# A change to a kernel

A Trainium2 kernel in raw Bass. Each change is traced through the code before it is run; then its result is given, and at the end why.

## The inputs

From the reference program:

~~~python
kernel_name = 'mk_decoder_postln_d1_seqx_r8_2a3434'
~~~

The reference program's inputs, by name, type and shape:

~~~text
x: float32 [4, 256, 256]
ctx_2048: float32 [4, 512, 256]
mask_BxS2_bk0: bool [4, 512]
L0_attn_Wq: float32 [2048, 256]
L0_attn_Wk: float32 [2048, 256]
L0_attn_Wv: float32 [2048, 256]
L0_attn_Wg: float32 [2048, 256]
L0_attn_Wo: float32 [256, 2048]
L0_attn_Ws1: float32 [16, 256]
L0_attn_Ws2: float32 [1024, 16]
L0_attn_bs2: float32 [1024]
L0_attn_g_norm_weight: float32 [128]
L0_ffn_router_weight: float32 [256]
L0_ffn_router_bias: float32 [1]
L0_ffn_w1: float32 [256, 1024]
L0_ffn_b1: float32 [1024]
L0_ffn_w2: float32 [1024, 256]
L0_ffn_b2: float32 [256]
~~~

## The kernel

This version passes the check below. Parts that the changes do not touch are left out, as marked.

~~~python
import numpy as np
import concourse.bass as bass
from concourse import mybir
from contextlib import ExitStack
F32 = mybir.dt.float32
F32R = mybir.dt.float32r
U8 = mybir.dt.uint8
I32 = mybir.dt.int32
ALU = mybir.AluOpType
ACT = mybir.ActivationFunctionType
AX = mybir.AxisListType.X
B, T, D = 4, 256, 256
H, DK, M, R = 16, 128, 64, 16
S2 = 512
DFF = 1024
P = 128
KT = D // P
TT = T // P
PAIRS = H // 2
UNITS = PAIRS * B
MT = S2 // P
FT = DFF // P
CLAMP = 32.0
EPS = 1e-5
NEG = -1e30
C_COS, C_SIN, C_TRI, C_ID, C_ONECOL, C_HALF, C_END = 0, 256, 512, 896, 1024, 1025, 1033
V_GN, V_B1, V_RW, V_RB, V_B2, V_END = 0, 1, 9, 265, 266, 522
W_TILE = 8 * DK
W_Q, W_K, W_VG = slice(0, 2 * DK), slice(2 * DK, 4 * DK), slice(4 * DK, 8 * DK)
W_S, W_END = KT * W_TILE, KT * W_TILE + 2 * M
def decoder_layer(nc, x_tok, x_feat, w_pairs, wo_pairs, ws1, consts, vectors, ctx_feat, ctx_tok,
                  mask, w1, w2, out):
    ctx = ExitStack()
    with ctx:
        def sb(name, shape, dt=F32):
            return ctx.enter_context(nc.sbuf_tensor(name, shape, dt))
        def sem(name):
            return ctx.enter_context(nc.semaphore(name))
        con = sb("con", [P, C_END])
# ... lines 40 to 47 left out
        s1 = sb("s1", [P, B * T], F32R)
# ... lines 49 to 66 left out
        at = sb("at", [P, 2, 384])
# ... lines 68 to 83 left out
        mneg = sb("mneg", [P, B, S2])
# ... lines 85 to 102 left out
        rprod = sb("rprod", [P, TT, D])
        rz, rt, rw = (sb(n, [P, B, TT]) for n in ("rz", "rt", "rw"))
        hT = w1raw[:, :, :].rearrange("p k (f t) -> p (k f) t", t=T)
        hTh, hTl = (a[:, :, :].rearrange("p k (f t) -> p (k f) t", t=T) for a in (xh, xl))
        x2h, x2l = (s1[:, n * KT * T:(n + 1) * KT * T].rearrange("p (k t) -> p k t", t=T) for n in range(2))
        w2s = rot[:, 0:FT * D].rearrange("p (f d) -> p f d", d=D)
        w2h, w2l = sb("w2h", [P, FT, D], F32R), sb("w2l", [P, FT, D], F32R)
        ps = ctx.enter_context(nc.psum_tensor("ps", [P, 8, 512], F32))
        ps_q, ps_k, ps_s = ps[:, 0, :], ps[:, 1, :], ps[:, 0, :]
        ps_vg = ps[:, 2:4, :]
        ps_aw = ps[:, 4:6, 0:384]
        ps_state = ps[:, 4, 384:512]
        ps_p, ps_ok, ps_qet = ps[:, 6, 0:256], ps[:, 6, 256:512], ps[:, 6, 0:256]
        ps_ogt = ps[:, 7, :]
        ld_con, ld_vec, ld_xf, ld_xt, ld_ws1 = (sem("ld_" + n) for n in ("con", "vec", "xf", "xt", "ws1"))
        ld_w, ld_wo = sem("ld_w"), sem("ld_wo")
        ld_wq0, ld_ws0, ld_wv0 = sem("ld_wq0"), sem("ld_ws0"), (sem("ld_wv00"), sem("ld_wv01"))
        ld_x1, ld_xr, ld_mask, ld_cos = (sem("ld_" + n) for n in ("x1", "xr", "mask", "cos"))
        wq_hi, wk_hi, wv_hi, ws_hi, wo_scaled, wo_hi = (
            sem(n) for n in ("wq_hi", "wk_hi", "wv_hi", "ws_hi", "wo_scaled", "wo_hi"))
        w_q, w_k, w_vg, w_s, w_wo = (sem("w_" + n) for n in ("q", "k", "vg", "s", "wo"))
        gn_ok, x0_hi, x1_hi, x0_ok, x1_ok, xr_hi, xr_ok = (
            sem(n) for n in ("gn_ok", "x0_hi", "x1_hi", "x0_ok", "x1_ok", "xr_hi", "xr_ok"))
        wv1_hi, wv1_ok, warm = sem("wv1_hi"), sem("wv1_ok"), sem("warm")
        ws1_hi, ws1_ok, s1_mm, s1_hi, s1_ok = (sem(n) for n in ("ws1_hi", "ws1_ok", "s1_mm", "s1_hi", "s1_ok"))
        ve_qsin, ve_qr = sem("ve_qsin"), sem("ve_qr")
        pe_q, pe_k, pe_s, pe_vg, pe_a, pe_p, pe_okt, pe_qet, pe_w2, pe_o, pe_ogt, pe_wo, pe_state = (
            sem("pe_" + n) for n in ("q", "k", "s", "vg", "a", "p", "okt", "qet", "w2", "o", "ogt", "wo", "state"))
        ac_swq, ac_swk, ac_at, ac_ogh, ac_es, ac_exp, ac_val, ac_th, ac_sq, ac_zq, ac_state = (
            sem("ac_" + n) for n in ("swq", "swk", "at", "ogh", "es", "exp", "val", "th", "sq", "zq", "state"))
        ve_ss, ve_at, ve_og, ve_qcos, ve_kcos, ve_ok, ve_mx, ve_qet, ve_ogl, ve_cum, ve_sc = (
            sem("ve_" + n) for n in ("ss", "at", "og", "qcos", "kcos", "ok", "mx", "qet", "ogl", "cum", "sc"))
        ve_gate, ve_enz, ve_wt, ve_acc = (sem("ve_" + n) for n in ("gate", "enz", "wt", "acc"))
        po_rstd, po_qsin, po_ksin, po_qr, po_kr = (
            sem("po_" + n) for n in ("rstd", "qsin", "ksin", "qr", "kr"))
        ld_tail, ld_w2 = sem("ld_tail"), sem("ld_w2")
        stored = sem("stored")
        w1_hi, w1_ok, mask_ok, mval_ok, valid_ok = (
            sem(n) for n in ("w1_hi", "w1_ok", "mask_ok", "mval_ok", "valid_ok"))
        t_bn1, t_mv1, t_var1, t_root1, t_x1, t_x1T, t_x1Ts = (
            sem("t_" + n) for n in ("bn1", "mv1", "var1", "root1", "x1", "x1T", "x1Ts"))
        t_sc, t_max, t_nmax, t_prob = (sem("t_" + n) for n in ("sc", "max", "nmax", "prob"))
        t_pT, t_pTs = sem("t_pT"), (sem("t_pTs0"), sem("t_pTs1"))
        t_pinv, t_pval, t_r, t_x2p, t_bn2, t_mv2, t_var2, t_root2, t_x2 = (
            sem("t_" + n) for n in ("pinv", "pval", "r", "x2p", "bn2", "mv2", "var2", "root2", "x2"))
        t_x2T, t_x2h, t_x2l, t_rprod, t_rz, t_rt, t_rw = (sem("t_" + n) for n in ("x2T", "x2h", "x2l", "rprod", "rz", "rt", "rw"))
        t_h, t_gelu = sem("t_h"), sem("t_gelu")
        t_hh = sem("t_hh")
        t_hl = [sem(f"t_hl{j}") for j in range(FT // 2)]
        w2_hi, w2_ok = sem("w2_hi"), sem("w2_ok")
        t_y, t_yb, t_x3, t_bn3, t_mv3, t_var3, t_root3, t_out = (
            sem("t_" + n) for n in ("y", "yb", "x3", "bn3", "mv3", "var3", "root3", "out"))
        ws1_raw = sc[:, 0:256].rearrange("p (k c) -> p k c", k=KT)
        ws1h, ws1l = ogh[:, 0:2, :], ogl[:, 0:2, :]
        raw_tiles = wraw[:, 0:W_S].rearrange("p (k c) -> p k c", k=KT)
        xraw = ctxf[:, 0:2, :, :].rearrange("p b k s -> p (b k s)").rearrange("p (k t) -> p k t", k=KT)
        S1_CHUNKS = ((6, slice(0, T)), (7, slice(T, 2 * T)), (6, slice(2 * T, 4 * T)))
        def after(eng, semaphore, count):
            if count > 0:
                eng.wait_ge(semaphore, count)
        SCORE_BANK, TURN_BANK, H_BANK = (1, 0), (1, 4), (3, 7, 2, 6)
        OUT_PARTS = [(b, slice(0, TT)) for b in range(B - 1)] + [(B - 1, slice(tt, tt + 1)) for tt in range(TT)]
        LAST = UNITS - 1
        WARM = 12
        def y_bank(u):
            return {LAST - 1: 7, LAST: 4}.get(u, 6)
        def o_bank(u, h):
            return 2 if h == 0 else 6 if u == LAST else 7
        def out_tile(u, h, tt):
            return ps[:, o_bank(u, h), tt * P:(tt + 1) * P]
        with nc.Block() as block:
            @block.sync
            def _(sp):
                by_tile = w_pairs[0][:, 0:W_S].rearrange("p (k c) -> p k c", k=KT)
                sp.dma_start(xraw[:, :, 0:T], x_feat[:, :, 0:T]).then_inc(ld_xf, 16)
                sp.dma_start(raw_tiles[:, :, W_Q], by_tile[:, :, W_Q]).then_inc(ld_wq0, 16)
                sp.dma_start(raw_tiles[:, :, W_K], by_tile[:, :, W_K]).then_inc(ld_w, 16)
                sp.dma_start(ws1_raw, ws1).then_inc(ld_ws1, 16)
                sp.dma_start(con[:, C_COS:C_TRI], consts[:, C_COS:C_TRI]).then_inc(ld_cos, 16)
                for k in range(KT):
                    sp.dma_start(raw_tiles[:, k, W_VG], by_tile[:, k, W_VG]).then_inc(ld_wv0[k], 16)
                sp.dma_start(wraw[:, W_S:W_END], w_pairs[0][:, W_S:W_END]).then_inc(ld_ws0, 16)
                sp.dma_start(con[:, C_TRI:C_END], consts[:, C_TRI:C_END]).then_inc(ld_con, 16)
                sp.dma_start(xraw[:, :, T:2 * T], x_feat[:, :, T:2 * T]).then_inc(ld_x1, 16)
                sp.dma_start(xraw[:, :, 2 * T:B * T], x_feat[:, :, 2 * T:B * T]).then_inc(ld_xr, 16)
# ... lines 188 to 214 left out
            def _(pe):
                def passes(o, pairs, first=True, last=True):
                    ops = [x for (ah, al, bh, bl) in pairs for x in ((ah, bh), (ah, bl), (al, bh))]
                    for n, (a, b) in enumerate(ops):
                        mm = pe.matmul(o, a, b, start=first and n == 0, stop=last and n == len(ops) - 1)
                    return mm
                def project(o, n, b, m):
                    cols, f = slice(b * T, (b + 1) * T), slice(m * P, (m + 1) * P)
                    return passes(o[:, (m % 2) * T:(m % 2 + 1) * T], [(wh[:, k, f], wl[:, k, f], xh[:, k, cols], xl[:, k, cols]) for k in range(KT)])
                def project_q(n):
                    p, b = divmod(n, B)
                    after(pe, ve_sc, n)
                    if b == 0:
                        pe.wait_ge(w_q, p + 1)
                    project(ps_q, n, b, 0)
                    project(ps_q, n, b, 1).then_inc(pe_q, 1)
                def project_k(n):
                    p, b = divmod(n, B)
                    after(pe, ve_kcos, n)
                    after(pe, ac_swk, 2 * n)
                    if b == 0:
                        pe.wait_ge(w_k, p + 1)
                    project(ps_k, n, b, 2)
                    project(ps_k, n, b, 3).then_inc(pe_k, 1)
                def project_vg(n, tt):
                    p, b = divmod(n, B)
                    after(pe, ac_val, TT * (n - 1) + tt + 1)
                    after(pe, ac_th, TT * (n - 1) + tt + 1)
                    after(pe, ve_gate, TT * (n - 1) + tt + 1)
                    if tt == 0:
                        after(pe, ve_og, n - 1)
                        after(pe, ac_sq, n - 1)
                    if b == 0:
                        pe.wait_ge(w_vg, p + 1)
                    t = slice((b * TT + tt) * P, (b * TT + tt + 1) * P)
                    for k in range(KT):
                        if n == 0 and k == 1:
                            pe.wait_ge(wv1_ok, 1)
                        mm = passes(ps_vg[:, tt, :], [(xh[:, k, t], xl[:, k, t], wh[:, k, W_VG], wl[:, k, W_VG])], k == 0, k == KT - 1)
                    mm.then_inc(pe_vg, 1)
                def slots(n):
                    p, b = divmod(n, B)
                    pe.wait_ge(ve_qcos, n + 1)
                    if n == 0:
                        pe.wait_ge(ve_qsin, 2)
                    else:
                        pe.wait_ge(ac_swq, n)
                    if b == 0:
                        pe.wait_ge(w_s, p + 1)
                    for tt in range(TT):
                        t = slice((b * TT + tt) * P, (b * TT + tt + 1) * P)
                        pe.matmul(ps_s[:, tt * P:(tt + 1) * P], s1[:, t], ws2[:, :], start=True, stop=True)
                    mm = pe.matmul(ps_s[:, T:2 * T], ws2[:, :], s1[:, b * T:(b + 1) * T], start=True, stop=True)
                    mm.then_inc(pe_s, 1)
                def scores(u):
                    after(pe, ve_wt, 2 * u)
                    if u == 0:
                        pe.wait_ge(ve_qr, 1)
                    else:
                        pe.wait_ge(po_qr, u)
                    for h in range(2):
                        pe.wait_ge(po_kr, 2 * u + h + 1)
                        a = h * T
                        pe.matmul(ps_aw[:, h, 0:T], kr[:, a:a + P], qr[:, a:a + T], start=True, stop=True)
                        pe.matmul(ps_aw[:, h, T:T + P], kr[:, a + P:a + T], qr[:, a + P:a + T], start=True, stop=True).then_inc(pe_a, 1)
                def slot_scores(u):
                    b = u % B
                    after(pe, ve_qet, u)
                    after(pe, ve_acc, u - 1)
                    pe.wait_ge(ac_es, u + 1)
                    pe.wait_ge(ve_at, 2 * u + 2)
                    heads = [slice(h * M, (h + 1) * M) for h in range(2)]
                    for h, m in enumerate(heads):
                        pe.matmul(ps_p[m, 0:T], es[:, b % 2, m], at[:, h, 0:T], start=True, stop=False)
                    for h, m in enumerate(heads):
                        mm = pe.matmul(ps_p[m, P:T], es[:, b % 2, P + h * M:P + (h + 1) * M], at[:, h, T:T + P], start=False, stop=True)
                    mm.then_inc(pe_p, 1)
                def carried_state(u):
                    b = u % B
                    after(pe, ac_state, u)
                    pe.wait_ge(ac_val, TT * u + 1)
                    for h in range(2):
                        m = slice(h * M, (h + 1) * M)
                        mm = pe.matmul(ps_state[m, :], es[:, b % 2, m], val[:, b % 2, 0, h * DK:(h + 1) * DK], start=True, stop=True)
                    mm.then_inc(pe_state, 1)
                def turn_scores(u):
                    pe.wait_ge(ve_ok, u + 1)
                    for tt in range(TT):
                        mm = pe.transpose(ps_ok[:, tt * P:(tt + 1) * P], okT[:, tt * P:(tt + 1) * P], ident)
                    mm.then_inc(pe_okt, 1)
                def turn_probs(u):
                    pe.wait_ge(ac_exp, u + 1)
                    for tt in range(TT):
                        mm = pe.transpose(ps_qet[:, tt * P:(tt + 1) * P], ee[:, tt, :], ident)
                    mm.then_inc(pe_qet, 1)
                def token_weights(u):
                    b = u % B
                    pe.wait_ge(ve_qet, u + 1)
                    pe.wait_ge(ac_state, u + 1)
                    for h in range(2):
                        m = slice(h * M, (h + 1) * M)
                        e = es[m, b % 2, T:2 * T]
                        pe.matmul(ps_aw[:, h, 0:P], e[:, 0:P], qeT[m, 0:P], start=True, stop=True)
                        pe.matmul(ps_aw[:, h, T:T + P], e[:, P:T], qeT[m, P:T], start=True, stop=True).then_inc(pe_w2, 1)
# ... lines 319 to 340 left out
                def turn_outputs(u):
                    pe.wait_ge(ve_og, u + 1)
                    if u == LAST:
                        pe.wait_ge(ve_acc, LAST)
                    for g in range(4):
                        mm = pe.transpose(ps_ogt[:, g * P:(g + 1) * P], og[:, g, :], ident)
                    mm.then_inc(pe_ogt, 1)
# ... lines 348 to 359 left out
                def slot_inner(c):
                    bank, t = S1_CHUNKS[c]
                    passes(ps[:, bank, 0:t.stop - t.start], [(ws1h[:, k, :], ws1l[:, k, :], xh[:, k, t], xl[:, k, t]) for k in range(KT)]).then_inc(s1_mm, 1)
                pe.wait_ge(warm, 1)
                for _ in range(WARM):
# ... lines 365 to 367 left out
                project_k(0)
                pe.wait_ge(ws1_ok, 1)
                slot_inner(0)
                for tt in range(TT):
                    project_vg(0, tt)
                pe.wait_ge(s1_ok, 2)
                slots(0)
                scores(0)
# ... lines 376 to 410 left out
                def readout(b):
                    for tt in range(TT):
                        pe.wait_ge(t_pTs[tt], b + 1)
                        if tt == 0:
                            after(pe, t_x2p, b)
                        for m in range(MT):
                            mm = pe.matmul(ps[:, 5, tt * D:(tt + 1) * D], probT[:, tt, m, :], ctxt[:, b, m, :], start=(m == 0), stop=(m == MT - 1))
                    mm.then_inc(t_r, 1)
                def turn_x2(b):
                    pe.wait_ge(t_x2, b + 1)
                    for k in range(KT):
                        for tt in range(TT):
                            mm = pe.transpose(ps[:, 6, (k * TT + tt) * P:(k * TT + tt + 1) * P], acc[:, b * TT + tt, k * P:(k + 1) * P], ident)
                    mm.then_inc(t_x2T, 1)
# ... lines 425 to 432 left out
                        c = slice(f * P, (f + 1) * P)
                        mm = passes(ps[:, H_BANK[f // 2], (f % 2) * T:(f % 2 + 1) * T],
                               [(w1h[:, k, c], w1l[:, k, c], x2h[:, k, :], x2l[:, k, :]) for k in range(KT)])
                        if f % 2 == 1:
                            mm.then_inc(t_h, 1)
                def down(b, tt, tiles=range(FT)):
                    bank = 5 if b == B - 1 and tt == 0 else 4
                    if bank == 5:
                        pe.wait_ge(t_x2p, B)
                    elif b == B - 1:
                        pe.wait_ge(t_x3, B - 1)
                    if b == 0 and tt == 0:
                        pe.wait_ge(w2_ok, 2)
                    t = slice(tt * P, (tt + 1) * P)
                    for f in tiles:
                        pe.wait_ge(t_hl[f // 2], b + 1)
                        mm = passes(ps[:, bank, tt * D:(tt + 1) * D], [(hTh[:, f, t], hTl[:, f, t], w2h[:, f, :], w2l[:, f, :])],
                                    first=(f == 0), last=(f == FT - 1))
                    if tiles[-1] == FT - 1 and (tt == TT - 1 or b == B - 1):
                        mm.then_inc(t_y, 1)
                def step(u):
                    scores(u)
                    project_q(u + 1)
                    if u == 1:
                        pe.wait_ge(s1_hi, 3)
                        pe.wait_ge(s1_ok, 6)
                    slot_scores(u)
                    carried_state(u)
                    project_k(u + 1)
                    turn_scores(u)
                    slots(u + 1)
                    turn_outputs(u - 1)
                    project_vg(u + 1, 0)
                    turn_probs(u)
                    project_vg(u + 1, 1)
                    if u == LAST - 1:
                        turn_x1(0)
                    token_weights(u)
                    carried_outputs(u)
                    project_out(u - 1)
                    outputs(u)
                def first_step():
                    pe.wait_ge(x1_ok, 1)
                    project_q(1)
                    slot_scores(0)
                    carried_state(0)
                    project_k(1)
                    slot_inner(1)
                    turn_scores(0)
                    project_vg(1, 0)
                    pe.wait_ge(s1_ok, 4)
                    slots(1)
                    turn_probs(0)
                    project_vg(1, 1)
                    token_weights(0)
                    pe.wait_ge(s1_hi, 2)
                    carried_outputs(0)
                    pe.wait_ge(xr_ok, 1)
                    slot_inner(2)
                    outputs(0)
                def last_step():
                    scores(LAST)
                    memory_scores(0, 0)
                    slot_scores(LAST)
                    carried_state(LAST)
                    turn_outputs(LAST - 1)
                    turn_scores(LAST)
                    memory_scores(0, 1)
                    turn_probs(LAST)
                    project_out(LAST - 1)
                    token_weights(LAST)
                    carried_outputs(LAST)
                    turn_memory(0, [0])
                    outputs(LAST)
# ... lines 507 to 543 left out
            def _(act):
                def copy(o, i):
                    return act.activation(o, i, ACT.Copy)
                def swap_q(n):
                    act.wait_ge(ve_qcos, n + 1)
                    after(act, po_qsin, n - 1)
                    copy(swq[0:64, :], ps_q[64:128, :])
                    copy(swq[64:128, :], ps_q[0:64, :]).then_inc(ac_swq, 1)
                def swap_k(n):
                    act.wait_ge(ve_kcos, n + 1)
                    after(act, po_ksin, 2 * n)
                    for h in range(2):
                        c = slice(h * T, (h + 1) * T)
                        copy(swk[0:64, c], ps_k[64:128, c])
                        copy(swk[64:128, c], ps_k[0:64, c]).then_inc(ac_swk, 1)
                def exp_slots(n):
                    b = n % B
                    act.wait_ge(ve_sc, n + 1)
                    after(act, pe_w2, 2 * (n - 1))
                    act.activation(es[:, b % 2, :], sc[:, :], ACT.Exp).then_inc(ac_es, 1)
                def exp_scores(u):
                    act.wait_ge(ve_mx, u + 1)
                    after(act, pe_qet, u)
                    after(act, ac_zq, u)
                    for g in range(4):
                        m = slice(g % 2 * M, (g % 2 + 1) * M)
                        ins = act.activation(ee[:, g // 2, m], ps_ok[:, g * M:(g + 1) * M], ACT.Exp, bias=nmx[:, g:g + 1],
                                             accum_out=sume[:, g:g + 1])
                    ins.then_inc(ac_exp, 1)
                def values(n, tt):
                    b = n % B
                    after(act, pe_o, n - 1)
                    act.wait_ge(pe_vg, TT * n + tt + 1)
                    copy(val[:, b % 2, tt, :], ps_vg[:, tt, 0:256]).then_inc(ac_val, 1)
                def gate_tanh(n, tt):
                    after(act, ve_gate, TT * (n - 1) + tt + 1)
                    act.wait_ge(pe_vg, TT * n + tt + 1)
                    act.activation(th[:, tt, :], ps_vg[:, tt, 256:512], ACT.Tanh, scale=0.5).then_inc(ac_th, 1)
                def off_diagonal(u):
                    after(act, pe_p, u)
                    for h in range(2):
                        act.wait_ge(pe_a, 2 * u + h + 1)
                        copy(at[:, h, P:T], ps_aw[:, h, P:T]).then_inc(ac_at, 1)
                def copy_state(u):
                    act.wait_ge(pe_state, u + 1)
                    after(act, pe_o, u)
                    copy(state[:, :], ps_state).then_inc(ac_state, 1)
                def square(u):
                    act.wait_ge(pe_o, u + 1)
                    after(act, ve_ss, u)
                    for h in range(2):
                        ins = act.activation(sq[:, h::2, 0:DK], ps[:, o_bank(u, h), 0:T].rearrange("p (a d) -> p a d", a=TT), ACT.Square)
                    ins.then_inc(ac_sq, 1)
                def square_sums(u):
                    act.wait_ge(ac_exp, u + 1)
                    after(act, ve_ss, u)
                    act.activation(sq[:, :, DK:DK + 1], sume[:, :].unsqueeze(2), ACT.Square, scale=float(DK * EPS) ** 0.5).then_inc(ac_zq, 1)
                def outputs_turned(u):
                    act.wait_ge(pe_ogt, u + 1)
                    after(act, pe_wo, u)
                    copy(ogh[:, :, :], ps_ogt.rearrange("p (a d) -> p a d", a=4)).then_inc(ac_ogh, 1)
                def split_q(p):
                    act.wait_ge(ld_w, 16 * p + 16)
                    after(act, pe_q, 4 * p)
                    copy(wh[:, :, W_Q], raw_tiles[:, :, W_Q]).then_inc(wq_hi, 1)
                def split_k(p):
                    act.wait_ge(ld_w, 16 * p + 16)
                    after(act, pe_k, 4 * p)
                    copy(wh[:, :, W_K], raw_tiles[:, :, W_K]).then_inc(wk_hi, 1)
                def split_vg(p):
                    after(act, pe_vg, TT * B * p)
                    copy(wh[:, :, W_VG], raw_tiles[:, :, W_VG]).then_inc(wv_hi, 1)
                def split_ws2(p):
                    if p == 0:
                        act.wait_ge(ld_ws0, 16)
                    else:
                        act.wait_ge(ld_w, 16 * p + 16)
                    after(act, pe_s, 4 * p)
                    copy(ws2[:, :], wraw[:, W_S:W_END]).then_inc(ws_hi, 1)
                def split_wo(p):
                    act.wait_ge(ld_wo, 16 * p + 16)
                    after(act, pe_wo, 4 * p)
                    act.activation(wos[:, :, :], woraw[:, :, :], ACT.Copy, scale=gn[:, 0:1]).then_inc(wo_scaled, 1)
                    act.wait_ge(wo_scaled, p + 1)
                    copy(woh[:, :, :], wos[:, :, :]).then_inc(wo_hi, 1)
                def inner_high(c):
                    bank, t = S1_CHUNKS[c]
                    act.wait_ge(s1_mm, c + 1)
                    act.activation(s1[:, t], ps[:, bank, 0:t.stop - t.start], ACT.Identity,
                                   bias=con[:, C_ONECOL:C_ONECOL + 1]).then_inc(s1_hi, 1)
                act.wait_ge(ld_wq0, 16)
                copy(wh[:, :, W_Q], raw_tiles[:, :, W_Q]).then_inc(wq_hi, 1)
                split_k(0)
                act.wait_ge(ld_ws1, 16)
                copy(ws1h, ws1_raw).then_inc(ws1_hi, 1)
                act.wait_ge(ld_wv0[0], 16)
                copy(wh[:, 0, W_VG], raw_tiles[:, 0, W_VG]).then_inc(wv_hi, 1)
                act.wait_ge(ld_wv0[1], 16)
                copy(wh[:, 1, W_VG], raw_tiles[:, 1, W_VG]).then_inc(wv1_hi, 1)
                split_ws2(0)
                act.wait_ge(ld_x1, 16)
                copy(xh[:, :, T:2 * T], xraw[:, :, T:2 * T]).then_inc(x1_hi, 1)
                act.wait_ge(ld_con, 16)
                inner_high(0)
# ... lines 648 to 653 left out
                def exp_memory(b, tt):
                    act.wait_ge(t_nmax, TT * b + tt + 1)
                    act.activation(prob[:, tt, :], prob[:, tt, :], ACT.Exp, bias=nmax[:, b, tt:tt + 1],
                                   scale=float(D) ** -0.5, accum_out=psums[:, b, tt:tt + 1]).then_inc(t_prob, 1)
                def memory_turned(b):
                    act.wait_ge(t_pT, TT * b + 2)
                    after(act, t_r, b)
                    copy(probT[:, 1, :, :], ps[:, TURN_BANK[1], :].rearrange("p (m t) -> p m t", m=MT)).then_inc(t_pTs[1], 1)
                def x2_turned(b):
                    act.wait_ge(t_x2T, b + 1)
                    if b == 0:
                        act.wait_ge(pe_s, UNITS)
                    after(act, t_h, FT // 2 * b)
                    copy(x2h, ps[:, 6, :].rearrange("p (k t) -> p k t", k=KT)).then_inc(t_x2h, 1)
                def gelu(b):
                    for f in range(FT):
# ... lines 670 to 675 left out
                        act.activation(hT[:, f, :], ps[:, H_BANK[f // 2], (f % 2) * T:(f % 2 + 1) * T], ACT.Gelu_apprx_tanh,
                                       bias=vec[:, V_B1 + f:V_B1 + f + 1]).then_inc(t_gelu, 1)
                def high_h(b, j):
                    act.wait_ge(t_gelu, FT * b + 2 * j + 2)
                    if j == 0:
                        after(act, t_y, b)
                        act.wait_ge(pe_vg, TT * UNITS)
                    copy(hTh[:, 2 * j:2 * j + 2, :], hT[:, 2 * j:2 * j + 2, :]).then_inc(t_hh, 1)
                def router(b):
                    act.wait_ge(t_rz, b + 1)
                    act.activation(rt[:, b, :], rz[:, b, :], ACT.Tanh, bias=halfrb[:, 0:1], scale=0.5).then_inc(t_rt, 1)
                def step(u):
                    p, b = divmod(u, B)
                    square(u - 1)
                    off_diagonal(u)
                    gate_tanh(u, 1)
                    if b == 1:
                        if u == 1:
                            act.wait_ge(gn_ok, 1)
                        split_wo(p)
                    swap_q(u + 1)
                    values(u, 1)
                    copy_state(u)
                    if b == 2 and p + 1 < PAIRS:
                        split_q(p + 1)
                    exp_scores(u)
                    if b == 2 and p + 1 < PAIRS:
                        split_ws2(p + 1)
                    outputs_turned(u - 1)
                    gate_tanh(u + 1, 0)
                    values(u + 1, 0)
                    swap_k(u + 1)
                    exp_slots(u + 1)
                    square_sums(u)
                    if b == 2 and p + 1 < PAIRS:
                        split_vg(p + 1)
                        split_k(p + 1)
                    if u == LAST - 1:
                        act.wait_ge(ld_tail, 48)
                        act.wait_ge(pe_k, UNITS)
                        copy(w1h[:, :, 0:512], w1raw[:, :, 0:512]).then_inc(w1_hi, 1)
                        act.wait_ge(pe_vg, TT * UNITS)
                        copy(w1h[:, :, 512:1024], w1raw[:, :, 512:1024]).then_inc(w1_hi, 1)
                def first_step():
                    off_diagonal(0)
                    act.wait_ge(ld_xr, 16)
                    copy(xh[:, :, 2 * T:B * T], xraw[:, :, 2 * T:B * T]).then_inc(xr_hi, 1)
                    swap_q(1)
                    copy_state(0)
                    inner_high(1)
                    exp_scores(0)
                    gate_tanh(1, 0)
                    values(1, 0)
                    swap_k(1)
                    exp_slots(1)
                    square_sums(0)
                    inner_high(2)
                def last_step():
                    square(LAST - 1)
                    off_diagonal(LAST)
                    gate_tanh(LAST, 1)
                    values(LAST, 1)
                    copy_state(LAST)
                    outputs_turned(LAST - 1)
                    exp_scores(LAST)
                    exp_memory(0, 0)
                    exp_memory(0, 1)
                    square_sums(LAST)
                first_step()
                for u in range(1, LAST):
                    step(u)
                last_step()
                act.wait_ge(ld_w2, 16)
                for half in range(2):
                    f = slice(half * FT // 2, (half + 1) * FT // 2)
                    copy(w2h[:, f, :], w2s[:, f, :]).then_inc(w2_hi, 1)
                square(UNITS - 1)
                memory_turned(0)
                outputs_turned(UNITS - 1)
                exp_memory(1, 0)
                x2_turned(0)
# ... lines 757 to 771 left out
            def _(ve):
                tri2 = tri.unsqueeze(1).broadcast_to([P, 2, P])
                cos2 = cos.unsqueeze(1).broadcast_to([P, 2, T])
                def heads(a):
                    return a.rearrange("p (h t) -> p h t", h=2)
                def groups(a, n=4):
                    return a.rearrange("p (g m) -> p g m", g=n)
                def diag(a):
                    return a.rearrange("p (c t) -> p c t", c=3)[:, 0:3:2, :]
                def times_cos(n, src, dst, ready, used, done):
                    ve.wait_ge(ready, n + 1)
                    after(ve, used, 2 * n if used is po_kr else n - 1)
                    ve.tensor_tensor(heads(dst[:, :]), heads(src), cos2, ALU.mult).then_inc(done, 1)
                def causal_scores(u):
                    after(ve, pe_p, u)
                    for h in range(2):
                        ve.wait_ge(ac_at, 2 * u + h + 1)
                        ve.tensor_tensor(diag(at[:, h, :]), diag(ps_aw[:, h, :]), tri2, ALU.mult).then_inc(ve_at, 1)
                def causal_weights(u):
                    after(ve, pe_o, u)
                    for h in range(2):
                        ve.wait_ge(pe_w2, 2 * u + h + 1)
                        ve.tensor_tensor(wt[:, h, :].rearrange("p (c t) -> p c t", c=2), diag(ps_aw[:, h, :]), tri2, ALU.mult).then_inc(ve_wt, 1)
                def clip(n):
                    ve.wait_ge(pe_s, n + 1)
                    after(ve, ac_es, n)
                    ve.tensor_scalar(sc[:, :], ps_s, CLAMP, -CLAMP, ALU.min, ALU.max).then_inc(ve_sc, 1)
                def cumulate(n):
                    ve.wait_ge(ac_es, n + 1)
                    after(ve, ve_enz, n)
                    e = es[:, n % 2, T:2 * T]
                    ve.tensor_tensor_scan(cum[:, :], e, ps_k[:, 0:T], 0.0, ALU.add, ALU.bypass).then_inc(ve_cum, 1)
                def inverse_sums(n):
                    ve.wait_ge(ve_cum, n + 1)
                    after(ve, ve_qet, n)
                    ve.reciprocal(enzT[:, :], cum[:, :]).then_inc(ve_enz, 1)
                def scaled_scores(u):
                    ve.wait_ge(pe_p, u + 1)
                    ve.wait_ge(ve_enz, u + 1)
                    after(ve, pe_okt, u)
                    ve.scalar_tensor_tensor(out=okT[:, :], in0=ps_p, scalar=float(DK) ** -0.5, in1=enzT[:, :],
                                            op0=ALU.mult, op1=ALU.mult).then_inc(ve_ok, 1)
                def max_scores(u):
                    ve.wait_ge(pe_okt, u + 1)
                    after(ve, ac_exp, u)
                    ve.tensor_reduce(nmx[:, :], groups(ps_ok), AX, ALU.max, negate=True).then_inc(ve_mx, 1)
                def slot_weights(u):
                    ve.wait_ge(pe_qet, u + 1)
                    after(ve, pe_w2, 2 * u)
                    ve.tensor_tensor(qeT[:, :], ps_qet, enzT[:, :], ALU.mult).then_inc(ve_qet, 1)
                def gates(n, tt):
                    ve.wait_ge(ac_th, TT * n + tt + 1)
                    ve.wait_ge(ac_val, TT * n + tt + 1)
                    ve.scalar_tensor_tensor(out=gate[:, n % 2, tt, :], in0=th[:, tt, :], scalar=1.0,
                                            in1=ps_vg[:, tt, 256:512], op0=ALU.add, op1=ALU.mult).then_inc(ve_gate, 1)
                def mean_square(u):
                    ve.wait_ge(ac_zq, u + 1)
                    ve.wait_ge(ac_sq, u + 1)
                    after(ve, po_rstd, u)
                    ve.tensor_reduce(ss[:, :], sq[:, :, :], AX, ALU.add).then_inc(ve_ss, 1)
# ... lines 832 to 841 left out
                def low_outputs(u):
                    ve.wait_ge(ac_ogh, u + 1)
                    after(ve, pe_wo, u)
                    ve.tensor_tensor(ogl[:, :, :], ps_ogt.rearrange("p (a d) -> p a d", a=4), ogh[:, :, :].bitcast(F32), ALU.subtract).then_inc(ve_ogl, 1)
                def accumulate(u):
                    b = u % B
                    ve.wait_ge(pe_wo, u + 1)
                    after(ve, ve_acc, u)
                    a = acc[:, b * TT:(b + 1) * TT, :]
                    ve.tensor_tensor(a, ps[:, y_bank(u), :].rearrange("p (a d) -> p a d", a=TT), a, ALU.add).then_inc(ve_acc, 1)
                def low_part(c):
                    return ve.tensor_tensor(wl[:, :, c], raw_tiles[:, :, c], wh[:, :, c].bitcast(F32), ALU.subtract)
                def low_ws2(p):
                    ve.wait_ge(ws_hi, p + 1)
                    ve.tensor_tensor(ws2[64:128, :], wraw[64:128, W_S:W_END], ws2[64:128, :].bitcast(F32), ALU.subtract).then_inc(w_s, 1)
                def low_inner(c):
                    bank, t = S1_CHUNKS[c]
                    ve.wait_ge(s1_hi, c + 1)
                    for q in (32, 96):
                        ve.scalar_tensor_tensor(out=s1[q:q + 32, t], in0=ps[q:q + 32, bank, 0:t.stop - t.start], scalar=con[q:q + 32, C_ONECOL:C_ONECOL + 1],
                                                in1=s1[q:q + 32, t].bitcast(F32), op0=ALU.add, op1=ALU.subtract).then_inc(s1_ok, 1)
                def mask_row(b):
                    if b == 0:
                        ve.wait_ge(ld_mask, 16)
                    ve.tensor_scalar(mneg[:, b, :], mrow[:, b, :].bitcast(U8), -NEG, NEG, ALU.mult, ALU.add).then_inc(mask_ok, 1)
                def any_valid():
                    ve.tensor_reduce(mval[:, :], mrow[:, :, :], AX, ALU.max).then_inc(mval_ok, 1)
                    ve.wait_ge(mval_ok, 1)
                    ve.tensor_scalar(valid[:, :], mval[:, :], 1.0, None, ALU.min).then_inc(valid_ok, 1)
                def low_x(t, done):
                    ve.tensor_tensor(xl[:, :, t], xraw[:, :, t], xh[:, :, t].bitcast(F32), ALU.subtract).then_inc(done, 1)
                def first_q_sin():
                    ve.wait_ge(pe_q, 1)
                    for a, o in ((64, 0), (0, 64)):
                        ve.tensor_tensor(heads(qsin[o:o + 64, :]), heads(ps_q[a:a + 64, :]), sin[a:a + 64, :].unsqueeze(1).broadcast_to([64, 2, T]), ALU.mult).then_inc(ve_qsin, 1)
                def first_q():
                    ve.wait_ge(ve_qcos, 1)
                    ve.wait_ge(ve_qsin, 2)
                    ve.tensor_tensor(qr[:, :], qcos[:, :], qsin[:, :], ALU.subtract).then_inc(ve_qr, 1)
# ... lines 881 to 913 left out
                def normalise(b, dst, mv, root, s_root, s_out, n=None, tiles=slice(0, TT)):
                    ve.wait_ge(s_root, (b if n is None else n) + 1)
                    for tt in range(tiles.start, tiles.stop):
                        ins = ve.tensor_scalar(dst(tt), acc[:, b * TT + tt, :], mv[:, b, tt, 0:1], root[:, b, tt:tt + 1], ALU.subtract, ALU.mult)
                    ins.then_inc(s_out, 1)
                def in_place(b):
                    return lambda tt: acc[:, b * TT + tt, :]
                def moments_x1(b):
                    ve.wait_ge(ve_acc, UNITS - B + b + 1)
                    moments(b, EPS, bn1, mv1, var1, t_bn1, t_mv1, t_var1)
                def norm_x1(b):
                    normalise(b, in_place(b), mv1, root1, t_root1, t_x1)
                def x1_turned(b):
                    ve.wait_ge(t_x1T, b + 1)
                    after(ve, t_sc, TT * b)
                    ve.tensor_copy(x1T[:, :, :, :], ps[:, 0, :].rearrange("p (a k t) -> p a k t", a=TT, k=KT)).then_inc(t_x1Ts, 1)
                def max_memory(b, tt):
                    ve.wait_ge(t_sc, TT * b + tt + 1)
# ... lines 932 to 939 left out
                def memory_turned(b):
                    ve.wait_ge(t_pT, TT * b + 1)
                    after(ve, t_r, b)
                    ve.tensor_copy(probT[:, 0, :, :], ps[:, TURN_BANK[0], :].rearrange("p (m t) -> p m t", m=MT)).then_inc(t_pTs[0], 1)
                    ve.wait_ge(t_prob, TT * b + TT)
                    ve.reciprocal(pinv[:, b, :], psums[:, b, :]).then_inc(t_pinv, 1)
# ... lines 946 to 949 left out
                def add_memory(b):
                    ve.wait_ge(t_r, b + 1)
                    ve.wait_ge(t_pval, b + 1)
                    for tt in range(TT):
                        ins = ve.scalar_tensor_tensor(out=acc[:, b * TT + tt, :], in0=ps[:, 5, tt * D:(tt + 1) * D], scalar=pval[:, b, tt:tt + 1],
                                                      in1=acc[:, b * TT + tt, :], op0=ALU.mult, op1=ALU.add)
                    ins.then_inc(t_x2p, 1)
                    ve.wait_ge(t_x2p, b + 1)
                    moments(b, EPS, bn2, mv2, var2, t_bn2, t_mv2, t_var2)
                def norm_x2(b):
                    normalise(b, in_place(b), mv2, root2, t_root2, t_x2)
                def router(b):
                    ve.wait_ge(t_x2, b + 1)
                    ve.tensor_tensor(rprod[:, :, :], acc[:, b * TT:(b + 1) * TT, :], vec[:, V_RW:V_RW + D].unsqueeze(1).broadcast_to([P, TT, D]), ALU.mult).then_inc(t_rprod, 1)
                    ve.wait_ge(t_rprod, b + 1)
                    ve.tensor_reduce(rz[:, b, :], rprod[:, :, :], AX, ALU.add).then_inc(t_rz, 1)
                def low_x2(b):
                    ve.wait_ge(t_x2h, b + 1)
                    ve.tensor_tensor(x2l, ps[:, 6, :].rearrange("p (k t) -> p k t", k=KT), x2h.bitcast(F32),
                                     ALU.subtract).then_inc(t_x2l, 1)
                def low_h(b, j):
                    ve.wait_ge(t_hh, FT // 2 * b + j + 1)
                    if j == 0:
                        after(ve, t_y, b)
                    ve.tensor_tensor(hTl[:, 2 * j:2 * j + 2, :], hT[:, 2 * j:2 * j + 2, :], hTh[:, 2 * j:2 * j + 2, :].bitcast(F32),
                                     ALU.subtract).then_inc(t_hl[j], 1)
                def router_weight(b):
                    ve.wait_ge(t_rt, b + 1)
# ... lines 978 to 984 left out
                def add_ffn(n):
                    b, tiles = OUT_PARTS[n]
                    ve.wait_ge(t_y, n + 1)
                    ve.wait_ge(t_yb, b + 1)
                    for tt in range(tiles.start, tiles.stop):
                        bank, a = 5 if b == B - 1 and tt == 0 else 4, acc[:, b * TT + tt, :]
                        ins = ve.scalar_tensor_tensor(out=a, in0=ps[:, bank, tt * D:(tt + 1) * D], scalar=rw[:, b, tt:tt + 1], in1=a, op0=ALU.mult, op1=ALU.add)
                    ins.then_inc(t_x3, 1)
                def moments_x3(n):
                    b, tiles = OUT_PARTS[n]
                    ve.wait_ge(t_x3, n + 1)
                    moments(b, EPS / 4, bn3, mv3, var3, t_bn3, t_mv3, t_var3, n, tiles)
                def norm_out(n):
                    b, tiles = OUT_PARTS[n]
                    normalise(b, in_place(b), mv3, root3, t_root3, t_out, n, tiles)
                def step(u):
                    p, b = divmod(u, B)
                    causal_scores(u)
                    mean_square(u - 1)
                    if u == LAST - 1:
                        moments_x1(0)
                    times_cos(u + 1, ps_q, qcos, pe_q, po_qr, ve_qcos)
                    scaled_scores(u)
                    gated(u - 1)
                    max_scores(u)
                    times_cos(u + 1, ps_k, kcos, pe_k, po_kr, ve_kcos)
                    clip(u + 1)
                    gates(u, 1)
                    if 4 <= u < 4 + B:
                        mask_row(u - 4)
                    if u == 8:
                        any_valid()
                    if u == LAST - 1:
                        norm_x1(0)
                    slot_weights(u)
                    low_outputs(u - 1)
                    gates(u + 1, 0)
                    if b == 2 and p + 1 < PAIRS:
                        low_ws2(p + 1)
                    causal_weights(u)
                    if u == LAST - 1:
                        x1_turned(0)
                    cumulate(u + 1)
                    inverse_sums(u + 1)
                    accumulate(u - 1)
                    if u == LAST - 1:
                        mean_square(u)
                def first_step():
                    causal_scores(0)
                    gates(0, 0)
                    times_cos(1, ps_q, qcos, pe_q, po_qr, ve_qcos)
                    inverse_sums(0)
                    scaled_scores(0)
                    gates(0, 1)
                    max_scores(0)
                    low_inner(1)
                    times_cos(1, ps_k, kcos, pe_k, po_kr, ve_kcos)
                    slot_weights(0)
                    gates(1, 0)
                    clip(1)
                    causal_weights(0)
                    cumulate(1)
                    inverse_sums(1)
                    low_inner(2)
                    ve.wait_ge(ld_vec, 16)
                    ve.tensor_scalar(halfrb[:, :], vec[:, V_RB:V_RB + 1], 0.5, None, ALU.mult)
                    ve.tensor_scalar(gn[:, :], vec[:, V_GN:V_GN + 1], 0.5 * float(DK) ** 0.5, None, ALU.mult).then_inc(gn_ok, 1)
                    ve.wait_ge(ld_xt, 16)
                    ve.wait_ge(gn_ok, 1)
                def last_step():
                    causal_scores(LAST)
                    gated(LAST - 1)
                    scaled_scores(LAST)
                    max_scores(LAST)
                    low_outputs(LAST - 1)
                    max_memory(0, 0)
                    slot_weights(LAST)
                    max_memory(0, 1)
                    accumulate(LAST - 1)
                    causal_weights(LAST)
                    gates(LAST, 1)
                first_step()
                for u in range(1, LAST):
                    step(u)
                last_step()
                memory_turned(0)
                moments_x1(1)
                mean_square(LAST)
# ... lines 1073 to 1121 left out
            def _(po):
                sin2 = sin.unsqueeze(1).broadcast_to([P, 2, T])
                def heads(a):
                    return a.rearrange("p (h t) -> p h t", h=2)
                def q_times_sin(n):
                    po.wait_ge(ac_swq, n)
                    after(po, po_qr, n - 1)
                    po.tensor_tensor(heads(qsin[:, :]), heads(swq[:, :]), sin2, ALU.mult).then_inc(po_qsin, 1)
                def rotate_q(n):
                    po.wait_ge(ve_qcos, n + 1)
                    po.wait_ge(po_qsin, n)
                    after(po, pe_a, 2 * n)
                    po.tensor_tensor(qr[:, :], qcos[:, :], qsin[:, :], ALU.add).then_inc(po_qr, 1)
                def rotate_k(n):
                    for h in range(2):
                        c = slice(h * T, (h + 1) * T)
                        po.wait_ge(ac_swk, 2 * n + h + 1)
                        after(po, po_kr, 2 * (n - 1) + h + 1)
                        po.tensor_tensor(ksin[:, c], swk[:, c], sin, ALU.mult).then_inc(po_ksin, 1)
                        po.wait_ge(ve_kcos, n + 1)
                        po.wait_ge(po_ksin, 2 * n + h + 1)
                        after(po, pe_a, 2 * (n - 1) + h + 1)
                        po.tensor_tensor(kr[:, c], kcos[:, c], ksin[:, c], ALU.add).then_inc(po_kr, 1)
                def inverse_root(u):
                    po.wait_ge(ve_ss, u + 1)
                    after(po, ve_og, u)
                    po.tensor_tensor(rstd[:, :], ss[:, :], con[:, C_HALF:C_HALF + 4], ALU.pow).then_inc(po_rstd, 1)
                def low_vg(p):
                    po.wait_ge(wv_hi, p + 1)
                    po.tensor_tensor(wl[:, :, W_VG], raw_tiles[:, :, W_VG],
                                     wh[:, :, W_VG].bitcast(F32), ALU.subtract).then_inc(w_vg, 1)
                def low_q(p):
                    po.wait_ge(wq_hi, p + 1)
                    after(po, pe_q, 4 * p)
                    po.tensor_tensor(wl[:, :, W_Q], raw_tiles[:, :, W_Q], wh[:, :, W_Q].bitcast(F32), ALU.subtract).then_inc(w_q, 1)
                def low_k(p):
                    po.wait_ge(wk_hi, p + 1)
                    after(po, pe_k, 4 * p)
                    po.tensor_tensor(wl[:, :, W_K], raw_tiles[:, :, W_K], wh[:, :, W_K].bitcast(F32), ALU.subtract).then_inc(w_k, 1)
                def low_wo(p):
                    po.wait_ge(wo_hi, p + 1)
                    po.tensor_tensor(wol[:, :, :], wos[:, :, :], woh[:, :, :].bitcast(F32), ALU.subtract).then_inc(w_wo, 1)
                for k, (high, done) in enumerate(((wv_hi, w_vg), (wv1_hi, wv1_ok))):
                    po.wait_ge(high, 1)
                    po.tensor_tensor(wl[:, k, W_VG], raw_tiles[:, k, W_VG], wh[:, k, W_VG].bitcast(F32), ALU.subtract).then_inc(done, 1)
                po.wait_ge(ld_cos, 16)
                rotate_k(0)
                def first_step():
                    po.wait_ge(xr_hi, 1)
                    po.tensor_tensor(xl[:, :, 2 * T:B * T], xraw[:, :, 2 * T:B * T], xh[:, :, 2 * T:B * T].bitcast(F32), ALU.subtract).then_inc(xr_ok, 1)
                    q_times_sin(1)
                    rotate_q(1)
                    rotate_k(1)
                def step(u):
                    p, b = divmod(u, B)
                    if b == 3 and p + 1 < PAIRS:
                        low_vg(p + 1)
                    inverse_root(u - 1)
                    if u == LAST - 1:
                        root(0, var1, root1, t_var1, t_root1)
                    if b == 1:
                        low_wo(p)
                    q_times_sin(u + 1)
                    if b == 2 and p + 1 < PAIRS:
                        low_q(p + 1)
                    rotate_q(u + 1)
                    rotate_k(u + 1)
                    if b == 2 and p + 1 < PAIRS:
                        low_k(p + 1)
                    if u == LAST - 1:
                        low_w1(0)
                def last_step():
                    inverse_root(LAST - 1)
                    low_w1(1)
                def low_w1(half):
                    c = slice(half * 512, (half + 1) * 512)
                    po.wait_ge(w1_hi, half + 1)
                    po.tensor_tensor(w1l[:, :, c], w1raw[:, :, c], w1h[:, :, c].bitcast(F32), ALU.subtract).then_inc(w1_ok, 1)
                def root(b, var, out_root, ready, done, n=None, tiles=slice(0, TT)):
                    po.wait_ge(ready, (b if n is None else n) + 1)
                    po.tensor_tensor(out_root[:, b, tiles], var[:, b, tiles], con[:, C_HALF:C_HALF + TT][:, tiles], ALU.pow).then_inc(done, 1)
                def low_w2(half):
                    f = slice(half * FT // 2, (half + 1) * FT // 2)
                    po.wait_ge(w2_hi, half + 1)
                    po.tensor_tensor(w2l[:, f, :], w2s[:, f, :], w2h[:, f, :].bitcast(F32), ALU.subtract).then_inc(w2_ok, 1)
                def low_h(b, j):
                    po.wait_ge(t_hh, FT // 2 * b + j + 1)
                    after(po, t_y, b)
                    po.tensor_tensor(hTl[:, 2 * j:2 * j + 2, :], hT[:, 2 * j:2 * j + 2, :], hTh[:, 2 * j:2 * j + 2, :].bitcast(F32),
                                     ALU.subtract).then_inc(t_hl[j], 1)
                first_step()
                for u in range(1, LAST):
# ... lines 1214 to 1233 left out
    con = np.zeros((P, C_END), np.float32)
# ... lines 1235 to 1242 left out
def kernel(x, ctx_2048, mask_BxS2_bk0, L0_attn_Wq, L0_attn_Wk, L0_attn_Wv, L0_attn_Wg, L0_attn_Wo, L0_attn_Ws1,
# ... lines 1244 to 1249 left out
    def by_partition(a, tiles):
        return a.reshape(tiles, P, -1).transpose(1, 0, 2)
# ... lines 1252 to 1282 left out
    aps = [nc.dram_tensor(n, a.shape, mybir.dt.from_np(a.dtype), kind="ExternalInput").ap() for n, a in arrays.items()]
    out = nc.dram_tensor("out", (P, B, TT, D), F32, kind="ExternalOutput").ap()
# ... lines 1285 to 1288 left out
~~~

## The check

Each version is built for the chip and then run in the instruction-level simulator with its race detector on. The run must end, and the outputs must be finite and agree with the reference within bounds. A version can fail by a data race, a semaphore race, a deadlock, NaN or inf, wrong values, a read of memory that it has not written, or a refusal by the build. The simulator fills memory that was never written with NaN and refuses most reads of bytes that still belong to an earlier tile.

## Change 1, to the kernel above

~~~diff
--- before.py
+++ after.py
@@ -124,7 +124,7 @@
         gn_ok, x0_hi, x1_hi, x0_ok, x1_ok, xr_hi, xr_ok = (
             sem(n) for n in ("gn_ok", "x0_hi", "x1_hi", "x0_ok", "x1_ok", "xr_hi", "xr_ok"))
         wv1_hi, wv1_ok, warm = sem("wv1_hi"), sem("wv1_ok"), sem("warm")
-        ws1_hi, ws1_ok, s1_mm, s1_hi, s1_ok = (sem(n) for n in ("ws1_hi", "ws1_ok", "s1_mm", "s1_hi", "s1_ok"))
+        ws1_hi, ws1_ok, s1_mm, s1_full, s1_hi, s1_ok = (sem(n) for n in ("ws1_hi", "ws1_ok", "s1_mm", "s1_full", "s1_hi", "s1_ok"))
         ve_qsin, ve_qr = sem("ve_qsin"), sem("ve_qr")
         pe_q, pe_k, pe_s, pe_vg, pe_a, pe_p, pe_okt, pe_qet, pe_w2, pe_o, pe_ogt, pe_wo, pe_state = (
             sem("pe_" + n) for n in ("q", "k", "s", "vg", "a", "p", "okt", "qet", "w2", "o", "ogt", "wo", "state"))
@@ -154,6 +154,7 @@
             sem("t_" + n) for n in ("y", "yb", "x3", "bn3", "mv3", "var3", "root3", "out"))
         ws1_raw = sc[:, 0:256].rearrange("p (k c) -> p k c", k=KT)
         ws1h, ws1l = ogh[:, 0:2, :], ogl[:, 0:2, :]
+        s1_raw = mneg[:, 0, :]
         raw_tiles = wraw[:, 0:W_S].rearrange("p (k c) -> p k c", k=KT)
         xraw = ctxf[:, 0:2, :, :].rearrange("p b k s -> p (b k s)").rearrange("p (k t) -> p k t", k=KT)
         S1_CHUNKS = ((6, slice(0, T)), (7, slice(T, 2 * T)), (6, slice(2 * T, 4 * T)))
@@ -454,12 +455,13 @@
                     scores(u)
                     project_q(u + 1)
                     if u == 1:
-                        pe.wait_ge(s1_hi, 3)
-                        pe.wait_ge(s1_ok, 6)
+                        pe.wait_ge(s1_full, 1)
                     slot_scores(u)
                     carried_state(u)
                     project_k(u + 1)
                     turn_scores(u)
+                    if u == 1:
+                        pe.wait_ge(s1_ok, 6)
                     slots(u + 1)
                     turn_outputs(u - 1)
                     project_vg(u + 1, 0)
@@ -729,7 +731,10 @@
                     swap_k(1)
                     exp_slots(1)
                     square_sums(0)
-                    inner_high(2)
+                    act.wait_ge(s1_mm, 3)
+                    act.activation(s1_raw, ps[:, S1_CHUNKS[2][0], :], ACT.Identity, bias=con[:, C_ONECOL:C_ONECOL + 1]).then_inc(s1_full, 1)
+                    act.wait_ge(s1_full, 1)
+                    copy(s1[:, S1_CHUNKS[2][1]], s1_raw).then_inc(s1_hi, 1)
                 def last_step():
                     square(LAST - 1)
                     off_diagonal(LAST)
@@ -1045,7 +1050,6 @@
                     causal_weights(0)
                     cumulate(1)
                     inverse_sums(1)
-                    low_inner(2)
                     ve.wait_ge(ld_vec, 16)
                     ve.tensor_scalar(halfrb[:, :], vec[:, V_RB:V_RB + 1], 0.5, None, ALU.mult)
                     ve.tensor_scalar(gn[:, :], vec[:, V_GN:V_GN + 1], 0.5 * float(DK) ** 0.5, None, ALU.mult).then_inc(gn_ok, 1)
@@ -1172,6 +1176,12 @@
                     q_times_sin(1)
                     rotate_q(1)
                     rotate_k(1)
+                    t = S1_CHUNKS[2][1]
+                    po.wait_ge(s1_hi, 3)
+                    po.wait_ge(po_kr, 4)
+                    for i, q in enumerate((32, 96)):
+                        po.tensor_tensor(s1[q:q + 32, t], s1_raw[q:q + 32, :], s1[q:q + 32, t].bitcast(F32), ALU.subtract).then_inc(s1_ok, 1)
+                        po.wait_ge(s1_ok, 5 + i)
                 def step(u):
                     p, b = divmod(u, B)
                     if b == 3 and p + 1 < PAIRS:
~~~

### Trace

1. The diff, hunk by hunk.
 - Semaphores: `s1_full` is added.
 - Views: `s1_raw = mneg[:, 0, :]`, [128, 512] F32.
 - PE `step(1)`: before `slot_scores(1)`, the waits `s1_hi` 3 and `s1_ok` 6 become `s1_full` 1. `s1_ok` 6 moves to just before `slots(2)`.
 - ACT `first_step`: `inner_high(2)` becomes an Identity from bank 6 into `s1_raw` (`s1_full`), then a copy into `s1[:, 512:1024]` (`s1_hi`).
 - DVE `first_step`: `low_inner(2)` is removed, with its wait `s1_hi` 3 and two `s1_ok` increments.
 - Pool `first_step`: two subtracts on partitions 32-63 and 96-127 of `s1`, with two `s1_ok` increments.

2. Operands and shapes. Chunk 2 is `(6, slice(2 * T, 4 * T))`, 512 columns, so `ps[:, 6, :]`, `s1_raw` and `s1[:, 512:1024]` all hold 512 per partition. No new buffer is allocated. Pool gets only SBUF operands; the Trainium skill's PSUM page bars GpSimd from PSUM, and the new form leaves PSUM to ACT. In each subtract all three operands start on the same partition, 32 or 96. The F32R output with an F32 bitcast input has the form of `low_vg`. Nothing here is illegal.

3. Values. Previously the low part was `(psum + onecol) - high`. Now `s1_raw` holds psum plus `con[:, C_ONECOL]` in F32, `s1` takes its F32R rounding, and Pool computes `s1_raw - s1` on the same quadrants. The other partitions keep the high part, as in `low_inner`. The result is the same quantity.

4. The ACT pair. `act.wait_ge(s1_mm, 3)` follows `slot_inner(2)`, the third increment. The copy reads `s1_raw` after `act.wait_ge(s1_full, 1)`, so the read-after-write on ACT has a completion wait. `s1_hi` counts 1 (chunk 0), 2 (chunk 1), 3 (this copy). `con` was already waited on by `act.wait_ge(ld_con, 16)`. Every byte of `s1_raw` is written before the copy or Pool reads it.

5. Can `s1_ok` be met by the wrong increments? DVE supplies 1-2 from chunk 0 and 3-4 from `low_inner(1)`. PE passes `pe.wait_ge(s1_ok, 4)` before `slots(1)`, and only later issues `slot_inner(2)`; that gives `s1_mm` 3, then `s1_hi` 3, then Pool. Pool's 5 and 6 therefore cannot precede DVE's 4. Pool waits for 5 before its second subtract, so the count rises in one order, and PE's waits at 2 and 4 cannot be met by Pool's increments.

6. Pool hazards. Pool waits `s1_hi` 3, after both ACT writes. `po.wait_ge(po_kr, 4)` counts two from `rotate_k(0)` and two from `rotate_k(1)`, both already issued, so it clears. The skill's GPSIMD page warns that consecutive Pool instructions do not synchronise the cores; the subtracts use disjoint quadrants, and waits on 5 and 6 stand after them anyway. In-place reading of `s1` uses the same address for input and output.

7. Bank 6 released early: may `slot_scores(1)` write `ps_p` while something still reads `slot_inner(2)`? The sole remaining reader is the ACT Identity, whose completion is `s1_full`. Both the ACT copy and Pool now read SBUF. Earlier readers of bank 6 were finished before `slot_inner(2)`: `exp_scores(0)` through `ac_exp` 1 in `turn_probs(0)`, `slot_weights(0)` through `ve_qet` 1 in `token_weights(0)`. DVE next touches bank 6 in `scaled_scores(1)`, behind `pe_p` 2, so it cannot collide with the Identity.

8. What else did the early wait on `s1_ok` 6 cover? It proved that DVE had passed `cumulate(1)`, which names `ps_k[:, 0:T]`, bank 1. `project_k(2)` writes bank 1 after `ve_kcos` 2 and `ac_swk` 4, and neither of those covers `cumulate(1)`. However, `slot_scores(1)` stands before it and waits `ve_at` 4, from `causal_scores(1)` in DVE `step(1)`. Before that instruction DVE passed `ve.wait_ge(ve_cum, 2)` in `inverse_sums(1)`, a completion wait for `cumulate(1)`. The bank 1 order therefore still stands.

9. Other work behind the moved wait. `carried_state(1)` waits `ac_state` 1 and `ac_val` 3 itself. Bank 4 is also read by `off_diagonal(1)` and `causal_scores(1)`, and `ve_at` 4 covers both, since DVE waited for each `ac_at`. `turn_scores(1)` has `ve_ok` 2. `es` for u=1 is covered by `ac_es` 2. None of these reads `s1` columns 512-1023.

10. First use of those columns: `slots(2)`, b=2, reads `s1[:, 512:768]`. The moved wait `s1_ok` 6 stands directly before it, and by way of Pool's wait it also implies `s1_hi` 3, so high and low rows are both in. `slots(1)` reads columns 256-511 only, apart from Pool's writes. `slots(3)` follows on PE with the count still at 6.

11. Removing the DVE block. Its neighbours are `inverse_sums(1)` before and the `ld_vec` work after. `scaled_scores(1)` waits `ve_enz` 2; `max_scores(1)` waits `ac_exp` 1; `clip(2)` waits `ac_es` 2 before overwriting `sc`; `mean_square(0)` waits `ac_zq` 1 and `ac_sq` 1; `causal_scores(1)` waits `pe_p` 1. Each printed instruction has its own wait, so nothing printed leaned on `s1_hi` 3.

12. Reuse of `mneg[:, 0, :]`. `mask_row(0)` writes it at DVE `step(4)`, since `if 4 <= u < 4 + B`. By then DVE has passed `clip(2)` in `step(1)`, which needs `pe_s` 3, from `slots(2)`, from `s1_ok` 6, after Pool's last read. The ACT copy is older still. `max_memory` and several allocation lines are left out; any other early use of `mneg` in them is not visible and is not assumed.

13. Deadlock. Pool's new wait needs ACT's end of `first_step`, which needs `s1_mm` 3, which needs PE at `slot_inner(2)`: `xr_ok` comes from Pool's first subtract, issued earlier. ACT's `swap_k(1)` precedes its new instructions, so `rotate_k(1)` is not blocked. PE `step(1)` reaches `slots(2)` needing `ac_swq` 2 from `swap_q(2)`, which needs `po_qsin` 1, already produced. `inverse_root(0)` only runs later on Pool; nothing that Pool's subtract awaits depends on its consumers. No cycle appears. From u=2 on the schedule is unchanged.

14. Weighing. The riskiest new access is the parking of chunk 2 in `mneg[:, 0, :]`, closed against `mask_row(0)` by the chain from `s1_ok` 6 through `pe_s` 3 in `clip(2)`. The lost bank 1 ordering is closed by `ve_at` 4 together with `ve_cum` 2. No printed line leaves a hazard open, so the version should pass; the remaining doubt is in the left-out lines.

Verdict before the run: it passes the check (chance of passing: 90 in 100).

### Result

The version passed the check. It also gave the right result on a Trainium2 chip.

## Why change 1 passed

A near version failed with a data race:

~~~text
RaceCondition: Serialization hazard (Pool instruction with Q7 core 2 reading SBUF partitions 32-47 then Pool instruction with Q7 core 0 reading SBUF partitions 32-47): the earlier instruction is Pool instruction #18 and engine Pool is only synchronized with Pool instructions through #17 when the current instruction issues; two Q7 cores both reading, or both writing, the same 16 SBUF partitions at the same time can corrupt data and hang the Pool engine (seen on trn2 hardware). Make the Pool engine wait for the earlier instruction's completion before it issues the current one.
Earlier instruction:
[cut]
~~~

From that version to this one:

~~~diff
--- before.py
+++ after.py
@@ -1179,4 +1179,5 @@
                     t = S1_CHUNKS[2][1]
                     po.wait_ge(s1_hi, 3)
+                    po.wait_ge(po_kr, 4)
                     for i, q in enumerate((32, 96)):
                         po.tensor_tensor(s1[q:q + 32, t], s1_raw[q:q + 32, :], s1[q:q + 32, t].bitcast(F32), ALU.subtract).then_inc(s1_ok, 1)
~~~

The tightest place is on Pool, between `rotate_k(1)` and the first subtract. The last `kr` add takes operands that start at partition 0, so its Q7 core 2 reads partitions 32-47. The first subtract starts at partition 32. Pool cores are counted from the operand's start partition, so there its core 0 reads the same 32-47.

`po.wait_ge(po_kr, 4)` makes Pool wait until all four `kr` adds have completed, two from `rotate_k(0)` and two from `rotate_k(1)`. `s1_hi` 3 does not do this: neither ACT's chain to it nor `slot_inner(2)` waits for `po_kr` 4.

The near version lacks only that line, and its run reports core 2 then core 0 reading partitions 32-47, synchronized only through #17. Instruction #18 is likely the second `kr` add: the wait on `po_ksin` 4 already covers the preceding `ksin` product.

The deciding rule comes from the message: two Q7 cores must not both read, or both write, the same 16 partitions at once.

The two subtracts use disjoint partitions. The wait on `s1_ok` 6 separates them from `inverse_root(0)`, which starts at partition 0 again.

The trace in hindsight. The forecast was right. Step 6 came nearest to the decision but did not say what the decisive line prevents: it counted `po_kr` 4 correctly as two plus two and noted only that it clears. Its remark on "disjoint quadrants" covers the two subtracts against each other, not the first subtract against the preceding `kr` add. Step 14 accordingly named `mneg[:, 0, :]` as the riskiest access; the near version failed on Pool's core mapping instead.

The mask reuse and bank 1 arguments recount correctly. Step 12 left open early uses of `mneg` in left-out lines, and step 13 touched left-out `gated`; the passing run settles both for the simulator.

To carry over. When a change adds Pool instructions whose operands start at a partition other than 0, map each Q7 core from that start and check for a completion wait on the preceding Pool instruction wherever different cores meet the same 16 partitions, reads included.
